# GroupNorm, top-2 gated expert MLPs and residual over image pixels

A Trainium2 kernel in raw Bass, and a series of changes to it. Each change is traced through the code, then its result is given.

The kernel walks 49 tiles of 512 pixels taken from 32 images; each tile passes through 4 experts of 3 hidden chunks, 588 chunks in all. The sync engine issues the DMAs, and PE runs `mm1` into four `z_ps` banks and `mm2` into `y_ps`, with each fp32 operand split into a high and a low part. The Vector engine normalises images, computes the gating, scales each chunk into `hid`, makes the low parts and adds bias and product into `res`; the Scalar engine makes the high parts and the exponentials, and GpSimd the inverse deviations. Tile 0's first chunks are evacuated early into `rows[:, 1]`, while `rows[:, t % 2]` later holds a tile's expert coefficients and its first gate weight. Every engine runs its own program, unrolled except for the conditional scan and ordered against the others by counting semaphores, with `dve_step` linking dependent Vector instructions.

## The inputs

The reference program's inputs, by name, type and shape:

~~~text
x: float32 [32, 384, 28, 28]
L0_conv_gate_w: float32 [384, 4]
L0_conv_gate_b: float32 [4]
L0_conv_w1: float32 [4, 384, 384]
L0_conv_b1: float32 [4, 384]
L0_conv_w2: float32 [4, 384, 384]
L0_conv_b2: float32 [4, 384]
~~~

## The kernel

This version passes the check below.

~~~python
import concourse.bass as bass
from concourse import mybir
from contextlib import ExitStack
B, C, PIX = 32, 384, 784
E, HID = 4, 384
P = 128
NJ = C // P
NK = HID // P
HALVES = 2
HALF = PIX // HALVES
T = 512
TILES = B * PIX // T
SLOTS = 3
GROUPS_PER_32 = 8
GN_EPS = 1e-5
QUART = PIX // 4
GJ = -(-QUART // 32)
ROWS = E + 1
UNITS = TILES * E
CHUNKS = UNITS * NK
TILE_CHUNKS = E * NK
ZB = 4
RING = 2 * NK
HIDS = 3
EARLY = 5
WARM = 9
SCAN_LINKS = 35
LEAD = 26
def pieces(t):
    parts, at = [], T * t
    while at < T * (t + 1):
        b, lo = divmod(at, PIX)
        n = min(PIX - lo, T * (t + 1) - at)
        parts.append((b, lo, n, at - T * t))
        at += n
    return parts
PIECES = [len(pieces(t)) for t in range(TILES)]
def parts_to(t):
    return sum(PIECES[:t + 1])
def slot_parts(t):
    return sum(PIECES[t % 2:t + 1:2])
def first_tile(n):
    return n * PIX // T
def last_tile(n):
    return ((n + 1) * PIX - 1) // T
def conv_moe(nc, x, gate_w, gate_b, w1, b1, w2, b2, out):
    f32, f32r, i32 = mybir.dt.float32, mybir.dt.float32r, mybir.dt.int32
    ALU, ACT, AX = mybir.AluOpType, mybir.ActivationFunctionType, mybir.AxisListType
    x_v = x.rearrange("b (p j) h w -> b p j (h w)", j=NJ)
    out_v = out.rearrange("b (p j) h w -> b p j (h w)", j=NJ)
    ctx = ExitStack()
    with ctx:
        def sb(name, shape, dt=f32):
            return ctx.enter_context(nc.sbuf_tensor(name, shape, dt))
        def pb(name, shape):
            return ctx.enter_context(nc.psum_tensor(name, shape, f32))
        def sem(name):
            return ctx.enter_context(nc.semaphore(name))
        x_hi = sb("x_hi", [P, 2, NJ, T], f32r)
        x_lo = sb("x_lo", [P, 2, NJ, T], f32r)
        h_hi = sb("h_hi", [P, RING, T], f32r)
        h_lo = sb("h_lo", [P, RING, T], f32r)
        w1_hi = sb("w1_hi", [P, E, NJ, HID], f32r)
        w1_lo = sb("w1_lo", [P, E, NJ, HID], f32r)
        w2_hi = sb("w2_hi", [P, E, NK, C], f32r)
        w2_lo = sb("w2_lo", [P, E, NK, C], f32r)
        gw_in = sb("gw_in", [P, NJ, E])
        gw_pad = sb("gw_pad", [P, NJ, 32])
        gb = sb("gb", [P, E])
        b1_sb = sb("b1_sb", [P, E, NK])
        b2_sb = sb("b2_sb", [P, E, NJ])
        x_raw = sb("x_raw", [P, SLOTS, NJ, PIX])
        rows = sb("rows", [P, 2, ROWS, T])
        res = sb("res", [P, 2, NJ, T])
        hid = sb("hid", [P, HIDS, T])
        w_in = sb("w_in", [P, 3, NJ * HID])
        slab = NJ * HID
        def slab_of(tile, i):
            return tile[:, i * slab:(i + 1) * slab]
        rows_flat = rows[:, :, :, :].rearrange("p h r t -> p (h r t)")
        res_flat = res[:, :, :, :].rearrange("p h j t -> p (h j t)")
        hid_flat = hid[:, :, :].rearrange("p h t -> p (h t)")
        w1_in = [slab_of(rows_flat, 0), slab_of(rows_flat, 1), slab_of(res_flat, 0), w_in[:, 0]]
        w2_in = [res_flat[:, NJ * T:NJ * T + slab], slab_of(hid_flat, 0), w_in[:, 1], w_in[:, 2]]
        early = rows[:, 1, 0:EARLY]
        st6 = sb("st6", [P, NJ * HALVES, 6])
        st = sb("st", [P, 2, 32])
        stT = sb("stT", [P, 2, GROUPS_PER_32, 4])
        pad = sb("pad", [1, 1])
        gsum = sb("gsum", [P, GROUPS_PER_32])
        gmean = sb("gmean", [P, GROUPS_PER_32])
        dev = sb("dev", [P, GROUPS_PER_32, 4])
        dev2 = sb("dev2", [P, GROUPS_PER_32, 4])
        gvar = sb("gvar", [P, GROUPS_PER_32])
        gvar_eps = sb("gvar_eps", [P, GROUPS_PER_32])
        minus_half = sb("minus_half", [P, GROUPS_PER_32])
        rstd = sb("rstd", [P, GROUPS_PER_32])
        back = sb("back", [P, 2, GROUPS_PER_32, 4])
        norm = sb("norm", [P, 2, 32])
        lg_rows = sb("lg_rows", [P, GJ * 32])
        lg_pix = sb("lg_pix", [P, GJ, 32])
        lg = sb("lg", [P, GJ, E])
        lg_max = sb("lg_max", [P, GJ])
        ex = sb("ex", [P, GJ, E])
        ssum = sb("ssum", [P, GJ])
        score = sb("score", [P, GJ, E])
        pair_hi = sb("pair_hi", [P, GJ, 2])
        pair_lo = sb("pair_lo", [P, GJ, 2])
        top1 = sb("top1", [P, GJ])
        top2 = sb("top2", [P, GJ])
        mid = sb("mid", [P, 2, GJ])
        gap = sb("gap", [P, GJ])
        zexp = sb("zexp", [P, GJ])
        den = sb("den", [P, GJ])
        w_second = sb("w_second", [P, GJ])
        wpix = sb("wpix", [P, GJ, 32])
        wrow = sb("wrow", [P, GJ * 32])
        wtmp = sb("wtmp", [P, GJ, E])
        order = sb("order", [P, GJ, E])
        pick = sb("pick", [P, GJ, E])
        pick_max = sb("pick_max", [P, GJ])
        onehot = sb("onehot", [P, 2, GJ, E])
        rest = sb("rest", [P, GJ, E])
        cnt = sb("cnt", [P, 2, E])
        cnt_img = sb("cnt_img", [P, 2, E])
        ones = sb("ones", [P, P])
        present = sb("present", [P, 2 * E])
        fewest = sb("fewest", [P, 1])
        missing = sb("missing", [P, 1], i32)
        bias01 = sb("bias01", [P, 2, NJ])
        bias_gap = sb("bias_gap", [P, NJ])
        y_ps = pb("y_ps", [P, NJ, 512])
        z_ps = pb("z_ps", [P, ZB, 512])
        g_ps = pb("g_ps", [P, 512])
        rows_dram = nc.dram_tensor("rows_dram", (32, B * PIX), f32).ap()
        small_loaded = sem("small_loaded")
        first_loaded = [sem(f"first_loaded{j}") for j in range(NJ)]
        w1_loaded = [sem(f"w1_loaded{e}") for e in range(E)]
        w2_loaded = [sem(f"w2_loaded{e}") for e in range(E)]
        whi_ready = [sem("w1hi_ready"), sem("w2hi_ready")]
        w1lo_ready = sem("w1lo_ready")
        w2lo_ready = sem("w2lo_ready")
        gw_loaded = sem("gw_loaded")
        wrow_again = sem("wrow_again")
        gw_ready = sem("gw_ready")
        const_ready = sem("const_ready")
        dve_step = sem("dve_step")
        flag_ready = sem("flag_ready")
        z_ready = sem("z_ready")
        early_done = sem("early_done")
        scaled = sem("scaled")
        hhi_ready = sem("hhi_ready")
        hlo_ready = sem("hlo_ready")
        unit_done = sem("unit_done")
        out_ready = sem("out_ready")
        tail_product = sem("tail_product")
        stored = sem("stored")
        wrow_ready = sem("wrow_ready")
        rows_written = sem("rows_written")
        first_row_loaded = sem("first_row_loaded")
        rows_loaded = [sem("rows_loaded0"), sem("rows_loaded1")]
        res_loaded = [sem("res_loaded0"), sem("res_loaded1")]
        gap_ready = sem("gap_ready")
        gexp_ready = sem("gexp_ready")
        class Sems:
            def __init__(self, pre):
                self.x_loaded = [[sem(pre + f"x_loaded{q}{h}") for h in range(HALVES)] for q in range(SLOTS)]
                self.var_ready = sem(pre + "var_ready")
                self.rstd_ready = sem(pre + "rstd_ready")
                self.xn_ready = sem(pre + "xn_ready")
                self.xhi_ready = sem(pre + "xhi_ready")
                self.xlo_ready = sem(pre + "xlo_ready")
                self.gate_ready = sem(pre + "gate_ready")
                self.gate_copied = sem(pre + "gate_copied")
                self.logit_ready = sem(pre + "logit_ready")
                self.exp_ready = sem(pre + "exp_ready")
                self.cnt_ready = sem(pre + "cnt_ready")
                self.cnt_summed = sem(pre + "cnt_summed")
        main = Sems("")
        scan = Sems("scan_")
        scan_step = sem("scan_step")
        scan_free = sem("scan_free")
        def half(h):
            return slice(h * HALF, (h + 1) * HALF)
        def load_x(sp, s, b, q, h):
            sp.dma_start(x_raw[:, q, :, half(h)], x_v[b][:, :, half(h)]).then_inc(s.x_loaded[q][h], 16)
        class Links:
            def __init__(self, eng, s, base):
                self.eng, self.s, self.base, self.n = eng, s, base, 0
            def inc(self, ins):
                self.n += 1
                ins.then_inc(self.s, 1)
            def wait(self):
                self.eng.wait_ge(self.s, self.base + self.n)
            def link(self, ins):
                self.inc(ins)
                self.wait()
        def stats(dve, s, loads, q, h, lk):
            dve.wait_ge(s.x_loaded[q][h], loads * 16)
            for j in range(NJ):
                ins = nc.vector.bn_stats(st6[:, HALVES * j + h], x_raw[:, q, j, half(h)])
            lk.inc(ins)
        def group_stats(dve, s, n, lk):
            lk.wait()
            nc.vector.memset(pad[:, :], 0.0)
            lk.link(nc.vector.bn_aggr(st[:, :, 0], st6[:, :, :].rearrange("p a b -> p (a b)")))
            lk.link(nc.vector.transpose(stT[:, :, :, :].rearrange("p a g f -> p (a g f)"),
                                        st[:, :, :].rearrange("p a b -> p (a b)")))
            lk.link(nc.vector.tensor_reduce(gsum[:, :], stT[:, 0], AX.X, ALU.add))
            lk.link(nc.vector.tensor_scalar(gmean[:, :], gsum[:, :], 0.25, None, ALU.mult))
            lk.link(nc.vector.tensor_tensor(dev[:, :, :], stT[:, 0],
                                            gmean[:, :].unsqueeze(2).to_broadcast([P, GROUPS_PER_32, 4]),
                                            ALU.subtract))
            lk.link(nc.vector.tensor_tensor(dev2[:, :, :], dev[:, :, :], dev[:, :, :], ALU.mult))
            lk.link(nc.vector.tensor_tensor(dev[:, :, :], dev2[:, :, :], stT[:, 1], ALU.add))
            lk.link(nc.vector.tensor_reduce(gvar[:, :], dev[:, :, :], AX.X, ALU.add))
            nc.vector.tensor_scalar(gvar_eps[:, :], gvar[:, :], 0.25, GN_EPS, ALU.mult,
                                    ALU.add).then_inc(s.var_ready, 1)
        def inverse_std(pool, s, n):
            pool.wait_ge(s.var_ready, n + 1)
            nc.gpsimd.tensor_tensor(rstd[:, :], gvar_eps[:, :], minus_half[:, :], ALU.pow).then_inc(s.rstd_ready, 1)
        def norm_columns(dve, s, n, lk):
            lk.inc(nc.vector.tensor_copy(back[:, 0], gmean[:, :].unsqueeze(2).to_broadcast([P, GROUPS_PER_32, 4])))
            dve.wait_ge(s.rstd_ready, n + 1)
            lk.link(nc.vector.tensor_copy(back[:, 1], rstd[:, :].unsqueeze(2).to_broadcast([P, GROUPS_PER_32, 4])))
            lk.link(nc.vector.transpose(norm[:, :, :].rearrange("p a b -> p (a b)"),
                                        back[:, :, :, :].rearrange("p a g f -> p (a g f)")))
        def normalise(dve, s, n, q, lo, hi):
            xs = x_raw[:, q, :, lo:hi]
            nc.vector.tensor_scalar(xs, xs, norm[:, 0, 0:1], norm[:, 1, 0:1],
                                    ALU.subtract, ALU.mult).then_inc(s.xn_ready, 1)
        def split_x_hi(act, t, i):
            b, lo, n, at = pieces(t)[i]
            act.wait_ge(main.xn_ready, HALVES * b + (1 if lo + n <= HALF or t == 0 else 2))
            if t >= 2:
                act.wait_ge(z_ready, TILE_CHUNKS * (t - 1))
            nc.scalar.copy(x_hi[:, t % 2, :, at:at + n], x_raw[:, b % SLOTS, :, lo:lo + n]).then_inc(
                main.xhi_ready, 1)
        def split_x_lo(dve, t, i):
            b, lo, n, at = pieces(t)[i]
            dve.wait_ge(main.xhi_ready, parts_to(t - 1) + i + 1)
            nc.vector.tensor_tensor(x_lo[:, t % 2, :, at:at + n], x_raw[:, b % SLOTS, :, lo:lo + n],
                                    x_hi[:, t % 2, :, at:at + n].bitcast(f32), ALU.subtract).then_inc(
                main.xlo_ready, 1)
        def gate_product(pe, s, n, q):
            pe.wait_ge(s.xn_ready, HALVES * (n + 1))
            for j in range(NJ):
                for g in range(4):
                    ins = nc.tensor.matmul(g_ps[32 * g:32 * (g + 1), 0:QUART], gw_pad[:, j],
                                           x_raw[:, q, j, g * QUART:(g + 1) * QUART],
                                           start=(j == 0), stop=(j == NJ - 1), tile_position=(0, 32 * g))
            ins.then_inc(s.gate_ready, 1)
        def gate_copy(act, s, n):
            act.wait_ge(s.gate_ready, n + 1)
            nc.scalar.copy(lg_rows[:, 0:QUART], g_ps[:, 0:QUART]).then_inc(s.gate_copied, 1)
        def over_experts(ap):
            return ap.unsqueeze(2).to_broadcast([P, GJ, E])
        def over_pixels(ap):
            return ap.unsqueeze(1).to_broadcast([P, GJ, E])
        def gate_logits(dve, s, n, lk):
            dve.wait_ge(s.gate_copied, n + 1)
            lk.link(nc.vector.transpose(lg_pix[:, :, :].rearrange("p c r -> p (c r)"), lg_rows[:, :]))
            lk.link(nc.vector.tensor_tensor(lg[:, :, :], lg_pix[:, :, 0:E], over_pixels(gb[:, :]), ALU.add))
            lk.link(nc.vector.tensor_reduce(lg_max[:, :], lg[:, :, :], AX.X, ALU.max))
            nc.vector.tensor_tensor(lg[:, :, :], lg[:, :, :], over_experts(lg_max[:, :]),
                                    ALU.subtract).then_inc(s.logit_ready, 1)
        def gate_exp(act, s, n):
            act.wait_ge(s.logit_ready, n + 1)
            nc.scalar.activation(ex[:, :, :], lg[:, :, :], ACT.Exp).then_inc(s.exp_ready, 1)
        def gate_top2(dve, s, n, lk):
            dve.wait_ge(s.exp_ready, n + 1)
            lk.link(nc.vector.tensor_reduce(ssum[:, :], ex[:, :, :], AX.X, ALU.add))
            lk.link(nc.vector.reciprocal(lg_max[:, :], ssum[:, :]))
            lk.link(nc.vector.tensor_tensor(score[:, :, :], ex[:, :, :], over_experts(lg_max[:, :]), ALU.mult))
            lk.inc(nc.vector.tensor_tensor(pair_hi[:, :, :], score[:, :, 0:2], score[:, :, 2:4], ALU.max))
            lk.link(nc.vector.tensor_tensor(pair_lo[:, :, :], score[:, :, 0:2], score[:, :, 2:4], ALU.min))
            lk.inc(nc.vector.tensor_tensor(top1[:, :], pair_hi[:, :, 0], pair_hi[:, :, 1], ALU.max))
            lk.inc(nc.vector.tensor_tensor(mid[:, 0], pair_hi[:, :, 0], pair_hi[:, :, 1], ALU.min))
            lk.link(nc.vector.tensor_tensor(mid[:, 1], pair_lo[:, :, 0], pair_lo[:, :, 1], ALU.max))
            lk.link(nc.vector.tensor_tensor(top2[:, :], mid[:, 0], mid[:, 1], ALU.max))
        def gate_gap(dve):
            nc.vector.tensor_tensor(gap[:, :], top2[:, :], top1[:, :], ALU.subtract).then_inc(gap_ready, 1)
        def gate_gap_exp(act, n):
            act.wait_ge(gap_ready, n + 1)
            nc.scalar.activation(zexp[:, :], gap[:, :], ACT.Exp).then_inc(gexp_ready, 1)
        def gate_weights(dve, n, lk):
            dve.wait_ge(gexp_ready, n + 1)
            lk.link(nc.vector.tensor_scalar(den[:, :], zexp[:, :], 1.0, None, ALU.add))
            lk.link(nc.vector.reciprocal(wpix[:, :, E], den[:, :]))
            lk.link(nc.vector.tensor_tensor(w_second[:, :], zexp[:, :], wpix[:, :, E], ALU.mult))
        def gate_coefs(lk, ready):
            lk.inc(nc.vector.tensor_tensor(wpix[:, :, 0:E], over_pixels(present[:, 0:E]),
                                           over_experts(wpix[:, :, E]), ALU.mult))
            lk.link(nc.vector.tensor_tensor(wtmp[:, :, :], over_pixels(present[:, E:2 * E]),
                                            over_experts(w_second[:, :]), ALU.mult))
            lk.link(nc.vector.tensor_tensor(wpix[:, :, 0:E], wpix[:, :, 0:E], wtmp[:, :, :], ALU.add))
            nc.vector.transpose(wrow[:, :], wpix[:, :, :].rearrange("p c r -> p (c r)")).then_inc(ready, 1)
        def count_picks(dve, lk):
            for rank, (sc, top) in enumerate(((score, top1), (rest, top2))):
                lk.link(nc.vector.tensor_tensor(pick[:, :, :], sc[:, :, :], over_experts(top[:, :]), ALU.is_equal))
                lk.link(nc.vector.tensor_tensor(pick[:, :, :], pick[:, :, :], order[:, :, :], ALU.mult))
                lk.link(nc.vector.tensor_reduce(pick_max[:, :], pick[:, :, :], AX.X, ALU.max))
                lk.link(nc.vector.scalar_tensor_tensor(onehot[:, rank], pick[:, :, :], 0.5,
                                                       over_experts(pick_max[:, :]), ALU.max, ALU.is_equal))
                if rank == 0:
                    lk.link(nc.vector.scalar_tensor_tensor(
                        rest[:, :, :], onehot[:, 0], -2.0, score[:, :, :], ALU.mult, ALU.add))
        def add_picks(dve, picks):
            return nc.vector.tensor_reduce(picks, onehot[:, :, :, :].rearrange("p r c e -> p r e c"), AX.X, ALU.add)
        def sum_counts(pe, s):
            pe.wait_ge(s.cnt_ready, 1)
            nc.tensor.matmul(g_ps[:, 0:2 * E], ones[:, :], cnt[:, :, :].rearrange("p r e -> p (r e)"),
                             start=True, stop=True).then_inc(s.cnt_summed, 1)
        def find_present(dve, s, lk):
            dve.wait_ge(s.cnt_summed, 1)
            lk.link(nc.vector.tensor_scalar(present[:, :], g_ps[:, 0:2 * E], 0.5, None, ALU.is_gt))
        def weight_lo(dve, which, e):
            src, hi, lo, ready = ((w1_in, w1_hi, w1_lo, w1lo_ready), (w2_in, w2_hi, w2_lo, w2lo_ready))[which]
            dve.wait_ge(whi_ready[which], e + 1)
            nc.vector.tensor_tensor(lo[:, e].rearrange("p j d -> p (j d)"), src[e],
                                    hi[:, e].rearrange("p j d -> p (j d)").bitcast(f32),
                                    ALU.subtract).then_inc(ready, 1)
        def mm1_early(pe, u, chunks, terms, counts=False):
            for i, term in enumerate(terms):
                if term == "hl":
                    pe.wait_ge(main.xlo_ready, 1)
                if term == "lh":
                    pe.wait_ge(w1lo_ready, u + 1)
                if term == "hh":
                    pe.wait_ge(main.xhi_ready, 1)
                    pe.wait_ge(whi_ready[0], u + 1)
                for k in chunks:
                    q = NK * u + k
                    if i == 0 and q >= ZB:
                        pe.wait_ge(early_done, q - ZB + 1)
                    ks = slice(k * P, (k + 1) * P)
                    for j in range(NJ):
                        w = (w1_hi, w1_lo)[term[0] == "l"][:, u, j, ks]
                        x = (x_hi, x_lo)[term[1] == "l"][:, 0, j]
                        ins = nc.tensor.matmul(z_ps[:, q % ZB], w, x, start=(i == 0 and j == 0),
                                               stop=(i == 2 and j == NJ - 1))
                    if counts and i == 0 and k == 0:
                        sum_counts(pe, main)
                    if i == 2:
                        ins.then_inc(z_ready, 1)
        def mm1(pe, u):
            t, e = divmod(u, E)
            if t == 0:
                pe.wait_ge(w1lo_ready, 1 + e)
            if e == 0:
                pe.wait_ge(main.xlo_ready, parts_to(t))
            for k in range(NK):
                q = NK * u + k
                if q < ZB + EARLY:
                    pe.wait_ge(early_done, q - ZB + 1)
                else:
                    pe.wait_ge(scaled, q - ZB + 1)
                z = z_ps[:, q % ZB]
                ks = slice(k * P, (k + 1) * P)
                for j in range(NJ):
                    hi, lo = x_hi[:, t % 2, j], x_lo[:, t % 2, j]
                    nc.tensor.matmul(z, w1_hi[:, e, j, ks], lo, start=(j == 0), stop=False)
                    nc.tensor.matmul(z, w1_lo[:, e, j, ks], hi, start=False, stop=False)
                    ins = nc.tensor.matmul(z, w1_hi[:, e, j, ks], hi, start=False, stop=(j == NJ - 1))
                ins.then_inc(z_ready, 1)
        def mm2(pe, u):
            t, e = divmod(u, E)
            tail = u == UNITS - 1
            if t == 0:
                pe.wait_ge(w2lo_ready, 1 + e)
            for k in range(NK):
                slot = (NK * u + k) % RING
                pe.wait_ge(hlo_ready, NK * u + k + 1)
                for m in range(NJ):
                    y = y_ps[:, m]
                    ms = slice(m * P, (m + 1) * P)
                    first, last = e == 0 and k == 0, e == E - 1 and k == NK - 1
                    if first and t:
                        pe.wait_ge(out_ready, t * NJ - NJ + m + 1)
                    nc.tensor.matmul(y, w2_hi[:, e, k, ms], h_lo[:, slot], start=first, stop=False)
                    nc.tensor.matmul(y, w2_lo[:, e, k, ms], h_hi[:, slot], start=False, stop=False)
                    ins = nc.tensor.matmul(y, w2_hi[:, e, k, ms], h_hi[:, slot], start=False, stop=last)
                    if tail and k == NK - 1:
                        ins.then_inc(tail_product, 1)
            if not tail:
                ins.then_inc(unit_done, 1)
        def relu_early(act, q):
            act.wait_ge(z_ready, q + 1)
            nc.scalar.activation(early[:, q], z_ps[:, q % ZB], ACT.Relu,
                                 bias=b1_sb[:, q // NK, q % NK:q % NK + 1]).then_inc(early_done, 1)
        def scale(dve, q):
            t, r = divmod(q, TILE_CHUNKS)
            e, k = divmod(r, NK)
            if q in (0, NK):
                dve.wait_ge((first_row_loaded, rows_loaded[0])[q // NK], (16, 32)[q // NK])
            elif r == 0:
                dve.wait_ge(rows_loaded[t % 2], 16 * (t // 2 + (1 if t % 2 else 2)))
            coef = rows[:, t % 2, e]
            if q >= HIDS:
                dve.wait_ge(hlo_ready, q - HIDS + 1)
            if q < EARLY:
                dve.wait_ge(early_done, q + 1)
                nc.vector.tensor_tensor(hid[:, q % HIDS], early[:, q], coef, ALU.mult).then_inc(scaled, 1)
                return
            dve.wait_ge(z_ready, q + 1)
            nc.vector.scalar_tensor_tensor(hid[:, q % HIDS], z_ps[:, q % ZB], b1_sb[:, e, k:k + 1], coef,
                                           ALU.add, ALU.mult).then_inc(scaled, 1)
        def split_h_hi(act, q):
            if q == RING:
                act.wait_ge(unit_done, 1)
            act.wait_ge(scaled, q + 1)
            nc.scalar.activation(h_hi[:, q % RING], hid[:, q % HIDS], ACT.Relu).then_inc(hhi_ready, 1)
        def split_h_lo(dve, q):
            dve.wait_ge(hhi_ready, q + 1)
            nc.vector.scalar_tensor_tensor(h_lo[:, q % RING], hid[:, q % HIDS], 0.0, h_hi[:, q % RING].bitcast(f32),
                                           ALU.max, ALU.subtract).then_inc(hlo_ready, 1)
        def add_bias(dve, t, lk):
            dve.wait_ge(res_loaded[t % 2], slot_parts(t) * 16)
            for m in range(NJ):
                xs = res[:, t % 2, m]
                lk.inc(nc.vector.scalar_tensor_tensor(xs, rows[:, t % 2, E], bias_gap[:, m:m + 1], xs,
                                                      ALU.mult, ALU.add))
        def add_product(dve, t, lk):
            lk.wait()
            if t < TILES - 1:
                dve.wait_ge(unit_done, E * (t + 1))
            for m in range(NJ):
                if t == TILES - 1:
                    dve.wait_ge(tail_product, m + 1)
                xs = res[:, t % 2, m]
                nc.vector.scalar_tensor_tensor(xs, y_ps[:, m], bias01[:, 1, m:m + 1], xs,
                                               ALU.add, ALU.add).then_inc(out_ready, 1)
        def store(sp, t):
            sp.wait_ge(out_ready, NJ * (t + 1))
            for b, lo, n, at in pieces(t):
                sp.dma_start(out_v[b][:, :, lo:lo + n], res[:, t % 2, :, at:at + n]).then_inc(stored, 16)
        def load_res(sp, t):
            if t >= 2:
                sp.wait_ge(stored, 16 * parts_to(t - 2))
            for b, lo, n, at in pieces(t):
                sp.dma_start(res[:, t % 2, :, at:at + n], x_v[b][:, :, lo:lo + n]).then_inc(res_loaded[t % 2], 16)
        def rows_out(sp, n):
            sp.wait_ge(wrow_ready, n + 1)
            sp.dma_start(rows_dram[:, n * PIX:(n + 1) * PIX].rearrange("r (g i) -> g r i", g=4),
                         wrow[:, 0:QUART]).then_inc(rows_written, 16)
        def rows_in(sp, t):
            sp.wait_ge(rows_written, 16 * (pieces(t)[-1][0] + 1))
            if t >= 2:
                sp.wait_ge(scaled, TILE_CHUNKS * (t - 1))
            sp.dma_start(rows[:, t % 2], rows_dram[0:ROWS, T * t:T * (t + 1)].unsqueeze(0).to_broadcast(
                [P, ROWS, T])).then_inc(rows_loaded[t % 2], 16)
        def place_of(sp, n):
            before = n - SLOTS
            sp.wait_ge(main.xlo_ready, parts_to(last_tile(before) - 1) + 1)
            sp.wait_ge(main.gate_ready, before + 1)
        def preparing(q):
            for n in range(2, B):
                off = q - (TILE_CHUNKS * first_tile(n) - LEAD)
                if -8 <= off <= 15:
                    yield n, off
        block = ctx.enter_context(nc.Block())
        @block.vector
        def _(dve):
            lk = Links(dve, dve_step, 0)
            nc.vector.memset(st[:, :, :], 1.0)
            nc.vector.memset(minus_half[:, :], -0.5)
            nc.vector.memset(ones[:, :], 1.0)
            nc.vector.memset(gw_pad[:, :, :], 0.0)
            nc.vector.memset(lg_rows[:, :], 0.0)
            nc.vector.memset(wpix[:, :, :], 0.0)
            for e in range(E):
                ins = nc.vector.memset(order[:, :, e:e + 1], float(E - e))
            ins.then_inc(const_ready, 1)
            dve.wait_ge(const_ready, 1)
            nc.vector.memset(order[:, GJ - 1:GJ], 0.0).then_inc(const_ready, 1)
            dve.wait_ge(const_ready, 2)
            for g in range(4):
                for e in range(E):
                    ins = nc.vector.memset(order[32 * g:32 * g + QUART % 32, GJ - 1:GJ, e:e + 1], float(E - e))
            ins.then_inc(const_ready, 1)
            dve.wait_ge(const_ready, 3)
            for i in range(NJ * HALVES):
                dve.wait_ge(first_loaded[i // HALVES], 16)
                ins = nc.vector.bn_stats(st6[:, i], x_raw[:, 0, i // HALVES, half(i % HALVES)])
            lk.inc(ins)
            group_stats(dve, main, 0, lk)
            dve.wait_ge(gw_loaded, 16)
            nc.vector.tensor_copy(gw_pad[:, :, 0:E], gw_in[:, :, :]).then_inc(gw_ready, 1)
            norm_columns(dve, main, 0, lk)
            normalise(dve, main, 0, 0, 0, T)
            normalise(dve, main, 0, 0, T, PIX)
            weight_lo(dve, 0, 0)
            split_x_lo(dve, 0, 0)
            dve.wait_ge(small_loaded, 48)
            gate_logits(dve, main, 0, lk)
            gate_top2(dve, main, 0, lk)
            gate_gap(dve)
            count_picks(dve, lk)
            add_picks(dve, cnt[:, :, :]).then_inc(main.cnt_ready, 1)
            gate_weights(dve, 0, lk)
            weight_lo(dve, 0, 1)
            find_present(dve, main, lk)
            lk.link(nc.vector.tensor_reduce(fewest[:, :], present[:, :], AX.X, ALU.min))
            nc.vector.tensor_scalar(missing[:, :], fewest[:, :], -1.0, 1.0, ALU.mult, ALU.add).then_inc(flag_ready, 1)
            gate_coefs(lk, wrow_ready)
            weight_lo(dve, 0, 2)
            dve.wait_ge(flag_ready, 1)
            flag = dve.value_load(missing[0:1, 0:1], min_val=0, max_val=1)
            with dve.If(flag > 0):
                nc.vector.memset(pad[:, :], 0.0).then_inc(scan_free, 1)
                with dve.Fori(1, B) as b:
                    n = b - 1
                    sk = Links(dve, scan_step, n * SCAN_LINKS)
                    for h in range(HALVES):
                        stats(dve, scan, b, 2, h, sk)
                    group_stats(dve, scan, n, sk)
                    norm_columns(dve, scan, n, sk)
                    for h in range(HALVES):
                        normalise(dve, scan, n, 2, h * HALF, (h + 1) * HALF)
                    gate_logits(dve, scan, n, sk)
                    gate_top2(dve, scan, n, sk)
                    count_picks(dve, sk)
                    sk.link(add_picks(dve, cnt_img[:, :, :]))
                    nc.vector.tensor_tensor(cnt[:, :, :], cnt[:, :, :], cnt_img[:, :, :],
                                            ALU.add).then_inc(scan_free, 1)
                    assert sk.n == SCAN_LINKS, sk.n
                dve.wait_ge(scan_free, B)
                nc.vector.tensor_copy(cnt_img[:, :, :], cnt[:, :, :]).then_inc(scan.cnt_ready, 1)
                sk = Links(dve, scan_step, (B - 1) * SCAN_LINKS)
                find_present(dve, scan, sk)
                gate_coefs(sk, wrow_again)
            for e in range(E):
                weight_lo(dve, 1, e)
            dve.wait_ge(w2lo_ready, 2)
            scale(dve, 0)
            def biases(lk):
                for rank in range(2):
                    lk.inc(nc.vector.tensor_scalar(bias01[:, rank], b2_sb[:, 0], present[:, E * rank:E * rank + 1],
                                                   None, ALU.mult))
                for e in range(1, E):
                    lk.wait()
                    for rank in range(2):
                        lk.inc(nc.vector.scalar_tensor_tensor(
                            bias01[:, rank], b2_sb[:, e], present[:, E * rank + e:E * rank + e + 1],
                            bias01[:, rank], ALU.mult, ALU.add))
                lk.wait()
                lk.link(nc.vector.tensor_tensor(bias_gap[:, :], bias01[:, 0], bias01[:, 1], ALU.subtract))
            for q in range(CHUNKS):
                t, r = divmod(q, TILE_CHUNKS)
                if r == 2 and t:
                    add_product(dve, t - 1, lk)
                if q < CHUNKS - 1:
                    scale(dve, q + 1)
                split_h_lo(dve, q)
                if r == 4 and t:
                    add_bias(dve, t, lk)
                if q == 2:
                    stats(dve, main, 1, 1, 0, lk)
                if q == 3:
                    stats(dve, main, 1, 1, 1, lk)
                if q == 4:
                    weight_lo(dve, 0, 3)
                if q == 5:
                    group_stats(dve, main, 1, lk)
                    split_x_lo(dve, 1, 0)
                if q == 6:
                    norm_columns(dve, main, 1, lk)
                    normalise(dve, main, 1, 1, 0, HALF)
                    normalise(dve, main, 1, 1, HALF, PIX)
                    split_x_lo(dve, 1, 1)
                if q == 7:
                    gate_logits(dve, main, 1, lk)
                    gate_top2(dve, main, 1, lk)
                    gate_gap(dve)
                if q == 8:
                    gate_weights(dve, 1, lk)
                    gate_coefs(lk, wrow_ready)
                if q == 9:
                    biases(lk)
                    add_bias(dve, 0, lk)
                for n, off in preparing(q):
                    if off == 0:
                        stats(dve, main, n // SLOTS + (n % SLOTS > 0), n % SLOTS, 0, lk)
                    if off == 1:
                        stats(dve, main, n // SLOTS + (n % SLOTS > 0), n % SLOTS, 1, lk)
                        group_stats(dve, main, n, lk)
                    if off == 3:
                        norm_columns(dve, main, n, lk)
                        normalise(dve, main, n, n % SLOTS, 0, HALF)
                    if off == 4:
                        normalise(dve, main, n, n % SLOTS, HALF, PIX)
                    if off == 10:
                        gate_logits(dve, main, n, lk)
                    if off == 11:
                        gate_top2(dve, main, n, lk)
                        gate_gap(dve)
                    if off == 13:
                        gate_weights(dve, n, lk)
                        gate_coefs(lk, wrow_ready)
                for i in range(2):
                    if r == 2 + i and t and t < TILES - 1 and i < PIECES[t + 1]:
                        split_x_lo(dve, t + 1, i)
            add_product(dve, TILES - 1, lk)
        @block.scalar
        def _(act):
            def weight_hi(which, e):
                src, hi, loaded = ((w1_in, w1_hi, w1_loaded), (w2_in, w2_hi, w2_loaded))[which]
                act.wait_ge(loaded[e], 16)
                nc.scalar.copy(hi[:, e].rearrange("p j d -> p (j d)"), src[e]).then_inc(whi_ready[which], 1)
            weight_hi(0, 0)
            weight_hi(0, 1)
            split_x_hi(act, 0, 0)
            weight_hi(0, 2)
            gate_copy(act, main, 0)
            gate_exp(act, main, 0)
            weight_hi(0, 3)
            act.wait_ge(small_loaded, 48)
            gate_gap_exp(act, 0)
            weight_hi(1, 0)
            for q in range(3):
                relu_early(act, q)
            weight_hi(1, 1)
            weight_hi(1, 2)
            relu_early(act, 3)
            weight_hi(1, 3)
            relu_early(act, 4)
            split_x_hi(act, 1, 0)
            act.wait_ge(flag_ready, 1)
            flag = act.value_load(missing[0:1, 0:1], min_val=0, max_val=1)
            with act.If(flag > 0):
                with act.Fori(1, B) as b:
                    n = b - 1
                    gate_copy(act, scan, n)
                    gate_exp(act, scan, n)
            for q in range(CHUNKS):
                t, r = divmod(q, TILE_CHUNKS)
                split_h_hi(act, q)
                if q == 6:
                    split_x_hi(act, 1, 1)
                if q == 7:
                    gate_copy(act, main, 1)
                    gate_exp(act, main, 1)
                    gate_gap_exp(act, 1)
                for n, off in preparing(q):
                    if off == 9:
                        gate_copy(act, main, n)
                    if off == 10:
                        gate_exp(act, main, n)
                    if off == 12:
                        gate_gap_exp(act, n)
                for i in range(2):
                    if r == 1 + i and t and t < TILES - 1 and i < PIECES[t + 1]:
                        split_x_hi(act, t + 1, i)
        @block.gpsimd
        def _(pool):
            pool.wait_ge(const_ready, 1)
            inverse_std(pool, main, 0)
            pool.wait_ge(flag_ready, 1)
            flag = pool.value_load(missing[0:1, 0:1], min_val=0, max_val=1)
            with pool.If(flag > 0):
                with pool.Fori(1, B) as b:
                    inverse_std(pool, scan, b - 1)
            for n in range(1, B):
                inverse_std(pool, main, n)
        @block.sync
        def _(sp):
            for j in range(NJ):
                sp.dma_start(x_raw[:, 0, j], x_v[0][:, j]).then_inc(first_loaded[j], 16)
            sp.dma_start(w1_in[0], w1[:, 0]).then_inc(w1_loaded[0], 16)
            sp.dma_start(gw_in[:, :, :], gate_w.rearrange("(p j) e -> p j e", j=NJ)).then_inc(gw_loaded, 16)
            sp.dma_start(w1_in[1], w1[:, 1]).then_inc(w1_loaded[1], 16)
            sp.dma_start(gb[:, :], gate_b.unsqueeze(0).to_broadcast([P, E])).then_inc(small_loaded, 16)
            sp.dma_start(b1_sb[:, :, :], b1).then_inc(small_loaded, 16)
            sp.dma_start(w1_in[2], w1[:, 2]).then_inc(w1_loaded[2], 16)
            sp.dma_start(b2_sb[:, :, :], b2).then_inc(small_loaded, 16)
            sp.dma_start(w1_in[3], w1[:, 3]).then_inc(w1_loaded[3], 16)
            for e in range(E):
                sp.dma_start(w2_in[e], w2[:, e]).then_inc(w2_loaded[e], 16)
            for h in range(HALVES):
                load_x(sp, main, 1, 1, h)
            sp.wait_ge(flag_ready, 1)
            flag = sp.value_load(missing[0:1, 0:1], min_val=0, max_val=1)
            with sp.If(flag > 0):
                with sp.Fori(1, B) as b:
                    sp.wait_ge(scan_free, b)
                    for h in range(HALVES):
                        load_x(sp, scan, b, 2, h)
                sp.wait_ge(wrow_again, 1)
            rows_out(sp, 0)
            sp.wait_ge(w1lo_ready, 2)
            sp.wait_ge(rows_written, 16)
            row = rows_dram[0:1, 0:T].unsqueeze(0).to_broadcast([P, 1, T])
            sp.dma_start(rows[:, 0, 0:1], row).then_inc(first_row_loaded, 16)
            for lo, hi in ((1, 3), (3, ROWS)):
                some = rows_dram[lo:hi, 0:T].unsqueeze(0).to_broadcast([P, hi - lo, T])
                sp.dma_start(rows[:, 0, lo:hi], some).then_inc(rows_loaded[0], 16)
            sp.wait_ge(w1lo_ready, 3)
            load_res(sp, 0)
            for h in range(HALVES):
                load_x(sp, main, 2, 2, h)
            sp.wait_ge(w2lo_ready, 1)
            load_res(sp, 1)
            for q in range(CHUNKS):
                t, r = divmod(q, TILE_CHUNKS)
                if r == 2 and t == 0:
                    rows_out(sp, 1)
                    sp.wait_ge(scaled, EARLY)
                    rows_in(sp, 1)
                if r == 2 and t and t < TILES - 1:
                    rows_in(sp, t + 1)
                if r == 4 and t:
                    store(sp, t - 1)
                if r == 5 and t and t < TILES - 1:
                    load_res(sp, t + 1)
                for n, off in preparing(q):
                    if off == -6 and n > 2:
                        place_of(sp, n)
                        for h in range(HALVES):
                            load_x(sp, main, n, n % SLOTS, h)
                    if off == 13:
                        rows_out(sp, n)
            for m in range(NJ):
                sp.wait_ge(out_ready, NJ * (TILES - 1) + m + 1)
                sp.dma_start(out_v[B - 1][:, m, PIX - T:PIX], res[:, (TILES - 1) % 2, m]).then_inc(stored, 16)
            sp.wait_ge(stored, 16 * (parts_to(TILES - 2) + NJ))
        @block.tensor
        def _(pe):
            pe.wait_ge(gw_ready, 1)
            pe.wait_ge(main.var_ready, 1)
            for _ in range(WARM):
                nc.tensor.matmul(g_ps[:, 0:P], ones[:, :], ones[:, :], start=True, stop=True)
            gate_product(pe, main, 0, 0)
            mm1_early(pe, 0, range(NK), ("hh", "lh", "hl"))
            mm1_early(pe, 1, range(NK), ("hh", "hl", "lh"), counts=True)
            mm1_early(pe, 2, range(NK), ("hh", "hl", "lh"))
            pe.wait_ge(flag_ready, 1)
            flag = pe.value_load(missing[0:1, 0:1], min_val=0, max_val=1)
            with pe.If(flag > 0):
                with pe.Fori(1, B) as b:
                    gate_product(pe, scan, b - 1, 2)
                sum_counts(pe, scan)
            for u in range(UNITS):
                for n in range(2, B):
                    if NK * u == TILE_CHUNKS * first_tile(n) - LEAD + 8:
                        gate_product(pe, main, n, n % SLOTS)
                if 1 < u < UNITS - 1:
                    mm1(pe, u + 1)
                if u == 2:
                    gate_product(pe, main, 1, 1)
                mm2(pe, u)
def kernel(x, L0_conv_gate_w, L0_conv_gate_b, L0_conv_w1, L0_conv_b1, L0_conv_w2, L0_conv_b2):
    import numpy as np
    import concourse.bacc as bacc
    from concourse.bass_utils import run_bass_kernel_spmd
    w1 = np.asarray(L0_conv_w1).reshape(E, HID, P, NJ).transpose(2, 0, 3, 1)
    w2 = np.asarray(L0_conv_w2).reshape(E, P, NJ, NK, P).transpose(4, 0, 3, 2, 1).reshape(P, E, NK, C)
    b1 = np.asarray(L0_conv_b1).reshape(E, NK, P).transpose(2, 0, 1)
    b2 = np.asarray(L0_conv_b2).reshape(E, P, NJ).transpose(1, 0, 2)
    arrays = {"x": x, "gate_w": L0_conv_gate_w, "gate_b": L0_conv_gate_b, "w1": w1, "b1": b1, "w2": w2, "b2": b2}
    arrays = {f"in_{k}": np.ascontiguousarray(v) for k, v in arrays.items()}
    nc = bacc.Bacc("TRN2", target_bir_lowering=False, num_devices=1)
    args = [nc.dram_tensor(k, v.shape, mybir.dt.from_np(v.dtype), kind="ExternalInput").ap()
            for k, v in arrays.items()]
    out = nc.dram_tensor("out", arrays["in_x"].shape, mybir.dt.float32, kind="ExternalOutput").ap()
    conv_moe(nc, *args, out)
    r = run_bass_kernel_spmd(nc, [arrays], core_ids=[0])
    return r.results[0]["out"]
~~~

## The check

Each version is built for the chip and then run in the instruction-level simulator with its race detector on. The run must end, and the outputs must be finite and agree with the reference within bounds. A version can fail by a data race (a PSUM bank conflict among them), a semaphore race, a deadlock, NaN or inf, wrong values, a read of memory that it has not written, or a refusal by the build. The simulator fills memory that was never written with NaN and refuses most reads of bytes that still belong to an earlier tile.

## Change 1, to the kernel above

~~~diff
--- before.py
+++ after.py
@@ -22,7 +22,7 @@
 ZB = 4
 RING = 2 * NK
 HIDS = 3
-EARLY = 5
+EARLY = 4
 WARM = 9
 SCAN_LINKS = 35
 LEAD = 26
@@ -82,7 +82,7 @@
         hid_flat = hid[:, :, :].rearrange("p h t -> p (h t)")
         w1_in = [slab_of(rows_flat, 0), slab_of(rows_flat, 1), slab_of(res_flat, 0), w_in[:, 0]]
         w2_in = [res_flat[:, NJ * T:NJ * T + slab], slab_of(hid_flat, 0), w_in[:, 1], w_in[:, 2]]
-        early = rows[:, 1, 0:EARLY]
+        early = rows[:, 1, 1:1 + EARLY]
         st6 = sb("st6", [P, NJ * HALVES, 6])
         st = sb("st", [P, 2, 32])
         stT = sb("stT", [P, 2, GROUPS_PER_32, 4])
@@ -343,13 +343,13 @@
                         sum_counts(pe, main)
                     if i == 2:
                         ins.then_inc(z_ready, 1)
-        def mm1(pe, u):
+        def mm1(pe, u, chunks=range(NK)):
             t, e = divmod(u, E)
             if t == 0:
                 pe.wait_ge(w1lo_ready, 1 + e)
             if e == 0:
                 pe.wait_ge(main.xlo_ready, parts_to(t))
-            for k in range(NK):
+            for k in chunks:
                 q = NK * u + k
                 if q < ZB + EARLY:
                     pe.wait_ge(early_done, q - ZB + 1)
@@ -386,7 +386,7 @@
                 ins.then_inc(unit_done, 1)
         def relu_early(act, q):
             act.wait_ge(z_ready, q + 1)
-            nc.scalar.activation(early[:, q], z_ps[:, q % ZB], ACT.Relu,
+            nc.scalar.activation(early[:, q], z_ps[:, q, 0:T], ACT.Relu,
                                  bias=b1_sb[:, q // NK, q % NK:q % NK + 1]).then_inc(early_done, 1)
         def scale(dve, q):
             t, r = divmod(q, TILE_CHUNKS)
@@ -552,7 +552,7 @@
                 if q < CHUNKS - 1:
                     scale(dve, q + 1)
                 split_h_lo(dve, q)
-                if r == 4 and t:
+                if r == (4 if t else 10):
                     add_bias(dve, t, lk)
                 if q == 2:
                     stats(dve, main, 1, 1, 0, lk)
@@ -570,14 +570,13 @@
                     split_x_lo(dve, 1, 1)
                 if q == 7:
                     gate_logits(dve, main, 1, lk)
+                if q == 8:
                     gate_top2(dve, main, 1, lk)
                     gate_gap(dve)
-                if q == 8:
+                if q == 9:
                     gate_weights(dve, 1, lk)
                     gate_coefs(lk, wrow_ready)
-                if q == 9:
                     biases(lk)
-                    add_bias(dve, 0, lk)
                 for n, off in preparing(q):
                     if off == 0:
                         stats(dve, main, n // SLOTS + (n % SLOTS > 0), n % SLOTS, 0, lk)
@@ -623,7 +622,6 @@
             weight_hi(1, 2)
             relu_early(act, 3)
             weight_hi(1, 3)
-            relu_early(act, 4)
             split_x_hi(act, 1, 0)
             act.wait_ge(flag_ready, 1)
             flag = act.value_load(missing[0:1, 0:1], min_val=0, max_val=1)
@@ -640,6 +638,7 @@
                 if q == 7:
                     gate_copy(act, main, 1)
                     gate_exp(act, main, 1)
+                if q == 8:
                     gate_gap_exp(act, 1)
                 for n, off in preparing(q):
                     if off == 9:
@@ -732,7 +731,7 @@
             gate_product(pe, main, 0, 0)
             mm1_early(pe, 0, range(NK), ("hh", "lh", "hl"))
             mm1_early(pe, 1, range(NK), ("hh", "hl", "lh"), counts=True)
-            mm1_early(pe, 2, range(NK), ("hh", "hl", "lh"))
+            mm1_early(pe, 2, range(2), ("hh", "hl", "lh"))
             pe.wait_ge(flag_ready, 1)
             flag = pe.value_load(missing[0:1, 0:1], min_val=0, max_val=1)
             with pe.If(flag > 0):
@@ -743,8 +742,8 @@
                 for n in range(2, B):
                     if NK * u == TILE_CHUNKS * first_tile(n) - LEAD + 8:
                         gate_product(pe, main, n, n % SLOTS)
-                if 1 < u < UNITS - 1:
-                    mm1(pe, u + 1)
+                if 0 < u < UNITS - 1:
+                    mm1(pe, u + 1, chunks=range(2 if u == 1 else 0, NK))
                 if u == 2:
                     gate_product(pe, main, 1, 1)
                 mm2(pe, u)
~~~

The change cuts the early chunks to four, shifts `early` by one row, computes chunk 8 in the main loop, and moves image 1's gating and tile 0's `add_bias` later. Two things are to be checked: whether chunk 8's `mm1` overwrites its `z_ps` bank only after `scale` has read it, and whether `add_bias` reads `rows[:, 0, E]` before `rows_in` for tile 2 may overwrite it.

With `EARLY` at 4, `q < ZB + EARLY` is 8 < 8 for chunk 8, so `mm1` waits for `scaled` 5. Bank 8 % 4 = 0 last held chunk 4, and the `scalar_tensor_tensor` of `scale` for chunk 4 reads it and makes the fifth increment. The bank is overwritten only after that read.

`rows_in` for tile 2 writes all of `rows[:, 0]`, row `E` included. It waits for `rows_written` 32, given by image 1's `rows_out`, and `scaled` 12, the increment of `scale` for chunk 11. The Vector engine issues that `scale` at `q == 10` through `scale(dve, q + 1)`. The line `if r == (4 if t else 10):` puts tile 0's `add_bias` in the same iteration, behind it and behind `split_h_lo(dve, q)`.

The three `add_bias` instructions read `rows[:, 0, E]` and increment only `dve_step`. The sync engine's first wait that depends on them is `store` of tile 0 at `q == 16`; `rows_in` stands at `q == 14`. The twelfth `scaled` precedes all three reads, so the DMA can replace row 4 under them, the third included: a data race on `rows`.

Verdict: it fails with a data race.

Result: the version failed with a data race.

~~~text
RaceCondition: Single-core race (core 0)
WRITE(rows) without proper synchronization with prior op READ(rows) which is DVE instruction #171, but this WRITE is only synchronized with DVE instructions through #167. The current op is SDMA packets on HWDGE queue of SP (qSPDynamicHW) engines 0,1,2,3,4,5,6,7,8,9,10,11,12,13,14,15 (#28 on engine 0).
Prior Instruction I-536 : DVE TensorScalarPtr out=[dt.float32@res_set+1024:[[3072, 128], [1, 512]]] in=[dt.float32@rows_set+2048:[[5120, 128], [1, 512]], dt.float32@bias_gap_set+2:[[3, 128], [1, 1]], dt.float32@res_set+1024:[[3072, 128], [1, 512]]] op0=AluOpType.mult reverse0=False op1=AluOpType.add reverse1=False apply_transpose=False is_tensor_scalar_addr=False is_scalar_tensor_tensor=True is_tensor_tensor_scan=False negate_second_output=False  update:S[dve_step]++1
[cut]
~~~

## Change 2, to the kernel above

~~~diff
--- before.py
+++ after.py
@@ -22,7 +22,7 @@
 ZB = 4
 RING = 2 * NK
 HIDS = 3
-EARLY = 5
+EARLY = 4
 WARM = 9
 SCAN_LINKS = 35
 LEAD = 26
@@ -82,7 +82,7 @@
         hid_flat = hid[:, :, :].rearrange("p h t -> p (h t)")
         w1_in = [slab_of(rows_flat, 0), slab_of(rows_flat, 1), slab_of(res_flat, 0), w_in[:, 0]]
         w2_in = [res_flat[:, NJ * T:NJ * T + slab], slab_of(hid_flat, 0), w_in[:, 1], w_in[:, 2]]
-        early = rows[:, 1, 0:EARLY]
+        early = rows[:, 1, 1:1 + EARLY]
         st6 = sb("st6", [P, NJ * HALVES, 6])
         st = sb("st", [P, 2, 32])
         stT = sb("stT", [P, 2, GROUPS_PER_32, 4])
@@ -343,13 +343,13 @@
                         sum_counts(pe, main)
                     if i == 2:
                         ins.then_inc(z_ready, 1)
-        def mm1(pe, u):
+        def mm1(pe, u, chunks=range(NK)):
             t, e = divmod(u, E)
             if t == 0:
                 pe.wait_ge(w1lo_ready, 1 + e)
             if e == 0:
                 pe.wait_ge(main.xlo_ready, parts_to(t))
-            for k in range(NK):
+            for k in chunks:
                 q = NK * u + k
                 if q < ZB + EARLY:
                     pe.wait_ge(early_done, q - ZB + 1)
@@ -386,7 +386,7 @@
                 ins.then_inc(unit_done, 1)
         def relu_early(act, q):
             act.wait_ge(z_ready, q + 1)
-            nc.scalar.activation(early[:, q], z_ps[:, q % ZB], ACT.Relu,
+            nc.scalar.activation(early[:, q], z_ps[:, q, 0:T], ACT.Relu,
                                  bias=b1_sb[:, q // NK, q % NK:q % NK + 1]).then_inc(early_done, 1)
         def scale(dve, q):
             t, r = divmod(q, TILE_CHUNKS)
@@ -623,7 +623,6 @@
             weight_hi(1, 2)
             relu_early(act, 3)
             weight_hi(1, 3)
-            relu_early(act, 4)
             split_x_hi(act, 1, 0)
             act.wait_ge(flag_ready, 1)
             flag = act.value_load(missing[0:1, 0:1], min_val=0, max_val=1)
@@ -640,6 +639,7 @@
                 if q == 7:
                     gate_copy(act, main, 1)
                     gate_exp(act, main, 1)
+                if q == 8:
                     gate_gap_exp(act, 1)
                 for n, off in preparing(q):
                     if off == 9:
@@ -732,7 +732,7 @@
             gate_product(pe, main, 0, 0)
             mm1_early(pe, 0, range(NK), ("hh", "lh", "hl"))
             mm1_early(pe, 1, range(NK), ("hh", "hl", "lh"), counts=True)
-            mm1_early(pe, 2, range(NK), ("hh", "hl", "lh"))
+            mm1_early(pe, 2, range(2), ("hh", "hl", "lh"))
             pe.wait_ge(flag_ready, 1)
             flag = pe.value_load(missing[0:1, 0:1], min_val=0, max_val=1)
             with pe.If(flag > 0):
@@ -743,8 +743,8 @@
                 for n in range(2, B):
                     if NK * u == TILE_CHUNKS * first_tile(n) - LEAD + 8:
                         gate_product(pe, main, n, n % SLOTS)
-                if 1 < u < UNITS - 1:
-                    mm1(pe, u + 1)
+                if 0 < u < UNITS - 1:
+                    mm1(pe, u + 1, chunks=range(2 if u == 1 else 0, NK))
                 if u == 2:
                     gate_product(pe, main, 1, 1)
                 mm2(pe, u)
~~~

The change cuts the early chunks to four, shifts `early` by one row, computes chunk 8 in the main loop, and issues image 1's `gate_gap_exp` one iteration later. Two things are to be checked: whether chunk 8's `mm1` overwrites its `z_ps` bank only after `scale` has read it, and whether `gate_weights` at `q == 8` can receive `gexp_ready` without a circular wait.

`mm1_early(pe, 2, range(2), ("hh", "hl", "lh"))` ends at chunk 7, and at `u == 1` `mm1` takes `range(2, 3)`, so chunk 8 is computed once, in bank 8 % 4 = 0. `q < ZB + EARLY` is 8 < 8, so it waits for `scaled` 5. The bank's previous chunk is 4, read from `z_ps` by the fifth `scale`, which needs `z_ready` 5 and `hlo_ready` 2; neither depends on chunk 8. The overwrite follows the read. The shifted `early` rows 1 to 4 are read by four `scale` calls before `rows_in` for tile 1, which waits for `scaled` 4.

On the Vector engine `gate_gap` stays at `q == 7` and makes `gap_ready` 2. At `q == 8`, `scale` for chunk 9 needs `z_ready` 10, from an `mm1` that waits for `scaled` 6. `split_h_lo` then needs `hhi_ready` 9. The Scalar engine supplies it at `q == 8` in `split_h_hi`, after `scaled` 9, issued by the Vector engine at `q == 7`. Its next wait, `gap_ready` 2, is for `gate_gap` at `q == 7`, which needs nothing from the Scalar engine past that iteration, so `gexp_ready` reaches 2 and `gate_weights` proceeds. No circle exists.

Verdict: it passes the check.

Result: the version passed the check.

## Change 3, on top of change 2

~~~diff
--- before.py
+++ after.py
@@ -552,7 +552,7 @@
                 if q < CHUNKS - 1:
                     scale(dve, q + 1)
                 split_h_lo(dve, q)
-                if r == 4 and t:
+                if r == (4 if t else 10):
                     add_bias(dve, t, lk)
                 if q == 2:
                     stats(dve, main, 1, 1, 0, lk)
@@ -570,12 +570,12 @@
                     split_x_lo(dve, 1, 1)
                 if q == 7:
                     gate_logits(dve, main, 1, lk)
+                if q == 8:
                     gate_top2(dve, main, 1, lk)
                     gate_gap(dve)
-                if q == 8:
+                if q == 9:
                     gate_weights(dve, 1, lk)
                     gate_coefs(lk, wrow_ready)
-                if q == 9:
                     biases(lk)
                     add_bias(dve, 0, lk)
                 for n, off in preparing(q):
~~~

The change moves image 1's `gate_top2` and `gate_weights` one iteration later and gives the general `add_bias` call a tile 0 case at `r == 10`. Two things are to be checked: whether every read of `rows[:, 0, E]` by `add_bias` is ordered before `rows_in` for tile 2, and whether `res[:, 0]` receives tile 0's `bias_gap` term exactly once.

The call at `q == 9` stays, so `add_bias` now runs for tile 0 at `q == 9` and again at `r == 10`. `rows_in` for tile 2 waits for `scaled` 12, made by `scale` for chunk 11, issued at `q == 10` ahead of the second call. The first call's reads of `rows[:, 0, E]` precede that increment; the second call's follow it unprotected.

Each call updates `xs = res[:, t % 2, m]` in place, so the `bias_gap` term is added twice. The first call ends in `lk.inc` without `lk.wait()`; the last wait on `dve_step` is for `bias_gap` in `biases`. Between the calls, `hlo_ready` 9, `z_ready` 12 and `hhi_ready` 11 trace back to the Vector engine's work on chunks 8, 7 and 10, all issued before the first call's write. The second call's `m` = 0 therefore reads `res[:, 0, 0]` unordered: a data race on `res`.

This is met before the `rows` conflict, which needs a DMA issued after `scaled` 12. The Trainium skill's page "VectorE: DVE Perf Modes" measures that one intervening Vector op removes such a stale read; four intervene here, so on a chip the harm to expect is the doubled term, and the `rows` overwrite if the DMA comes early enough.

Verdict: it fails with a data race.

Result: the version failed with a data race.

~~~text
RaceCondition: Single-core race (core 0)
READ(res) without proper synchronization with prior op WRITE(res) which is DVE instruction #167, but this READ is only synchronized with DVE instructions through #166.
Prior Instruction I-529 : DVE TensorScalarPtr wait:S[res_loaded0]>=16 out=[dt.float32@res_set:[[3072, 128], [1, 512]]] in=[dt.float32@rows_set+2048:[[5120, 128], [1, 512]], dt.float32@bias_gap_set:[[3, 128], [1, 1]], dt.float32@res_set:[[3072, 128], [1, 512]]] op0=AluOpType.mult reverse0=False op1=AluOpType.add reverse1=False apply_transpose=False is_tensor_scalar_addr=False is_scalar_tensor_tensor=True is_tensor_tensor_scan=False negate_second_output=False  update:S[dve_step]++1
[cut]
~~~
